# A change to a kernel

A Trainium2 kernel in raw Bass. Each change is traced through the code before it is run; then its result is given, and at the end why.

## The inputs

From the reference program:

~~~python
kernel_name = 'mk_flamingo_gated_d2_seqx_r8_8fa4c2'
~~~

The reference program's inputs, by name, type and shape:

~~~text
x: float32 [4, 256, 128]
ctx_1024: float32 [4, 1601, 128]
itok_BxSx64_0_2047: int32 [4, 256, 64]
g_xattn: float32 [2]
g_ffn: float32 [2]
L0_xattn_W_q: float32 [128, 128]
L0_xattn_W_kv_down: float32 [128, 128]
L0_xattn_W_kv_up: float32 [256, 128]
L0_xattn_W_out: float32 [128, 128]
L0_ffn_W1: float32 [128, 512]
L0_ffn_b1: float32 [512]
L0_ffn_quantum_phases: float32 [512]
L0_ffn_quantum_weights_real: float32 [512]
L0_ffn_quantum_weights_imag: float32 [512]
L0_ffn_W2: float32 [512, 128]
L0_ffn_b2: float32 [128]
L1_xattn_Wq: float32 [128, 1024]
L1_xattn_bq: float32 [1024]
L1_xattn_Wk: float32 [128, 1024]
L1_xattn_bk: float32 [1024]
L1_xattn_Wv: float32 [128, 1024]
L1_xattn_bv: float32 [1024]
L1_xattn_Wo: float32 [1024, 128]
L1_xattn_bo: float32 [128]
L1_xattn_ln_gamma: float32 [128]
L1_xattn_ln_beta: float32 [128]
L1_ffn_w_gate: int32 [384, 128]
L1_ffn_w_up: int32 [384, 128]
L1_ffn_w_down: int32 [128, 384]
~~~

## The kernel

This version passes the check below. Parts that the changes do not touch are left out, as marked.

~~~python
from contextlib import ExitStack
import numpy as np
import concourse.bass as bass
from concourse import mybir
F32 = mybir.dt.float32
F32R = mybir.dt.float32r
BF16 = mybir.dt.bfloat16
I32 = mybir.dt.int32
ALU = mybir.AluOpType
ACT = mybir.ActivationFunctionType
AX = mybir.AxisListType
P = 128
B, SQ, SKV = 4, 256, 1601
ROWS = B * SQ
NT = ROWS // P
QT = SQ // P
EPS = 1e-5
# ... lines 18 to 23 stand in the diff
GW = GH * HD0
NEVER = -1e30
BLOCKS = -(-SKV // KEYS0)
H1, HD1 = 16, 64
PAIRS = H1 // 2
IT = B * PAIRS
SCALE1 = HD1 ** -0.5
NK = -(-SKV // P)
TK = SKV // NK
LASTK = SKV - (NK - 1) * TK
SPAD = SKV + 1
CHUNK = [(0, 402), (402, 400), (802, 400), (1202, 400)]
NC = len(CHUNK)
MAXAT = [(5, 1), (5, 2), (6, 0), (6, 1), (6, 2), (7, 0), (7, 1), (7, 2), (8, 0), (8, 1), (8, 2),
         (9, 0), (9, 1), (9, 2), (10, 0), (10, 1)]
VG = -(-NK // 4)
PACK = 3 * P + 2
PACKO = P + 1
F0, FC0 = 512, 4
F1, FC1 = 384, 3
MAGIC = 1.5 * 2.0 ** 23
TWO_PI_HI = 6.28125
TWO_PI_LO = 2 * np.pi - 6.28125
PI_DOWN = 3.1415925
def program(nc, x, ctxT, ctx0, idx, gates, wq4, wk4, select, wdT, wvT, woT, w1, b1, theta, wre, wim, w2, b2,
            wqkv, wout, bo, gamma, beta, wgT, wupT, wdnT, out):
    with ExitStack() as stack:
        def sb(name, shape, dt=F32):
            return stack.enter_context(nc.sbuf_tensor(name, shape, dt))
        def sem(name):
            return stack.enter_context(nc.semaphore(name))
        early = ExitStack()
        def eb(name, shape, dt=F32):
            return early.enter_context(nc.sbuf_tensor(name, shape, dt))
        X = sb("X", [P, NT, P])
        XN = sb("XN", [P, NT, P])
        XNT = sb("XNT", [P, ROWS])
        stats = sb("stats", [P, NT, 6])
        mv = sb("mv", [P, NT, 2])
        std = sb("std", [P, NT])
        rstd = sb("rstd", [P, NT])
        ident = sb("ident", [P, P])
        identb = sb("identb", [P, P], BF16)
        gate = sb("gate", [P, 4])
        graw = sb("graw", [P, 4])
        flag = sb("flag", [1, 1], I32)
        W1 = sb("W1", [P, F0])
        W2 = sb("W2", [P, FC0, P])
        fcol = sb("fcol", [P, 4, FC0])
# ... lines 73 to 77 left out
        Y = sb("Y", [P, NT, P])
# ... lines 79 to 82 left out
        K0 = eb("K0", [P, GROUPS, B * KEYS0], F32R)
        V0 = eb("V0", [P, B * KT0, P])
# ... lines 85 to 88 left out
        idxi = eb("idxi", [P, NT, PICK], I32)
        idxf = eb("idxf", [P, NT, PICK])
# ... lines 91 to 103 left out
        O0T = eb("O0T", [P, P])
        flags = eb("flags", [P, 4])
        flagrow = eb("flagrow", [1, P])
        away = eb("away", [P, NT, PICK])
# ... lines 108 to 144 left out
        PS = stack.enter_context(nc.psum_tensor("PS", [P, 8, 512], F32))
# ... lines 146 to 148 left out
        s_const0, s_const = sem("const_cleared"), sem("const_ready")
# ... lines 150 to 158 left out
        s_oh, s_cnt, s_c1, s_log, s_nv, s_mask = (sem(n) for n in (
            "onehot_ready", "counts_ready", "count1_ready", "log_ready", "never_ready", "mask_ready"))
        s_qm = sem("masked_q_ready")
        s_s0, s_t0, s_nb, s_p0, s_pt, s_pts, s_o0, s_rec, s_on0, s_ot, s_ots, s_y0 = (
# ... lines 163 to 200 left out
        def all_blocks(engine, before, tile_start, block, tile_end, after=lambda: None):
            with engine.If(outside(engine) >= 1):
                before()
                with engine.Fori(0, B) as b:
# ... lines 205 to 210 left out
                after()
# ... lines 212 to 223 left out
        def ln_vector(v, k, src, dst):
            for t in range(NT):
                v.bn_stats(stats[:, t, :], src[:, t, :]).then_inc(s_ln, 1)
            v.wait_ge(s_ln, 2 * NT * k + NT)
            for t in range(NT):
                v.bn_aggr(mv[:, t, :], stats[:, t, :]).then_inc(s_ln, 1)
            v.wait_ge(s_ln, 2 * NT * (k + 1))
# ... lines 231 to 234 left out
            for t in range(NT):
                v.tensor_scalar(dst[:, t, :], src[:, t, :], mv[:, t, 0:1], rstd[:, t:t + 1],
                                ALU.subtract, ALU.mult).then_inc(s_xn, 1)
        def ln_scalar(a, k):
            a.wait_ge(s_var, k + 1)
            a.activation(std[:, :], std[:, :], ACT.Sqrt).then_inc(s_std, 1)
        def transpose_tensor(pe, k, ln):
            pe.wait_ge(s_xn, NT * (ln + 1))
            for n in range(2):
                if k:
                    pe.wait_ge(s_xnt, 2 * k)
                for t in range(4 * n, 4 * n + 4):
                    last = pe.transpose(PS[:, 6 + n, (t % 4) * P:(t % 4 + 1) * P], XN[:, t, :],
                                        ident[:, :])
                last.then_inc(s_tp, 1)
        def transpose_scalar(a, k):
            for n in range(2):
                a.wait_ge(s_tp, 2 * k + n + 1)
                a.activation(XNT[:, 512 * n:512 * (n + 1)], PS[:, 6 + n, :], ACT.Copy)\
                    .then_inc(s_xnt, 1)
        @block.sync
        def _(sp):
# ... lines 257 to 259 left out
            sp.dma_start(C0.rearrange("p (b k) -> p b k", b=B),
# ... lines 261 to 277 left out
            def reload():
                sp.wait_ge(s_x0, NT)
# ... lines 280 to 317 left out
            sp.wait_ge(s_xn, 2 * NT)
# ... lines 319 to 322 left out
            for b in range(B):
# ... lines 324 to 338 left out
            sp.wait_ge(s_x0, NT * 4)
# ... lines 340 to 342 left out
        def _(pool):
# ... lines 344 to 347 left out
            pool.wait_ge(s_const0, 2)
            for m in (ident, identb):
                pool.affine_select(out=m[:, :], in_=m[:, :], compare_op=ALU.not_equal, fill=1.0,
                                   base=0, pattern=[[-1, P]], channel_multiplier=1)\
                    .then_inc(s_const, 1)
            pool.wait_ge(s_const, 2)
            pool.wait_ge(s_w0, 16 * 7)
            pool.wait_ge(s_prol, 4 * GROUPS)
            masked_q(pool, 0, 0).then_inc(s_qm, 1)
            pool.wait_ge(s_qm, 1)
            masked_q(pool, 1, 1).then_inc(s_qm, 1)
            with pool.Fori(1, NT // 2) as j:
                for u in range(2):
                    pool.wait_ge(s_s0, 8 * (2 * j + u - 1))
                    pool.wait_ge(s_qm, 2 * j + u)
                    masked_q(pool, 2 * j + u, u).then_inc(s_qm, 1)
            pool.wait_ge(s_xn, 2 * NT)
            for n in range(8):
                pool.wait_ge(s_red, n + 1)
                if n:
                    pool.wait_ge(s_dv, n)
                pool.tensor_scalar(ff[:, n % 3, 2, :], ff[:, n % 3, 1, :], PI_DOWN, -PI_DOWN, ALU.min,
                                   ALU.max).then_inc(s_dv, 1)
            pool.wait_ge(s_dv, 8)
            pool.memset(KB[HD1:, :, :, :].bitcast(F32), 0.0).then_inc(s_ones, 1)
            pool.wait_ge(s_ones, 1)
            pool.memset(QB[HD1:, :, :, :].bitcast(F32), 0.0).then_inc(s_ones, 1)
            pool.wait_ge(s_ones, 2)
            pool.memset(VH[:, :, :, :, HD1:].bitcast(F32), 1.0).then_inc(s_ones, 1)
            pool.wait_ge(s_ones, 3)
            pool.memset(VL[:, :, :, :, HD1:].bitcast(F32), 0.0).then_inc(s_ones, 1)
            pool.wait_ge(s_ones, 4)
            pool.memset(KB[HD1:HD1 + 2, :, :, :].bitcast(F32), 1.0).then_inc(s_ones, 1)
            def low_part(i, u, kt):
                n = NK * i + kt
                pool.wait_ge(s_pr, n + 1)
                if not (isinstance(n, int) and n < 2):
                    pool.wait_ge(s_pvl, n - 1)
                m = TK if kt < NK - 1 else LASTK
                c = (u + kt) % 2
                pool.tensor_tensor(PL[0:m, c, :], PR[0:m, c, :], PH[0:m, c, :].bitcast(F32),
                                   ALU.subtract).then_inc(s_pl, 1)
            for kt in range(NK):
                low_part(0, 0, kt)
            with pool.Fori(0, IT // 2 - 1) as j:
                for u in (1, 0):
                    for kt in range(NK):
                        low_part(2 * j + 2 - u, u, kt)
            for kt in range(NK):
# ... lines 397 to 407 stand in the diff
                        pe.wait_ge(s_proe, n - 5)
                    else:
                        pe.wait_ge(s_prol, n - 7 if last_what == "k" else n - 9)
                if n == 2:
                    pe.wait_ge(s_proe, 2)
                if what == "q" and g == half == 0:
                    pe.wait_ge(s_xnt, 2)
                if what == "v":
                    for t in range(4 * half, 4 * half + 4):
                        last = pe.matmul(PS[:, bank, (t % 4) * P:(t % 4 + 1) * P],
                                         CKV[:, t * P:(t + 1) * P], w0[:, 1, :], start=True, stop=True)
                else:
                    weights, source = {"c": (w0[:, 0, :], C0), "k": (wk[:, g, :], CKV),
                                       "q": (wq[:, g, :], XNT[:, :])}[what]
                    last = pe.matmul(PS[:, bank, :], weights, source[:, cols], start=True, stop=True)
                last.then_inc(s_pro, 1)
# ... lines 424 to 433 stand in the diff
            def scores0(t, b, u, hp):
                n = 8 * t + hp
                if hp == 0:
                    pe.wait_ge(s_qm, t + 1)
                if not (isinstance(n, int) and n < 2):
                    pe.wait_ge(s_t0, n - 1)
                for r in range(2):
                    last = pe.matmul(PS[:, hp % 2, r * KEYS0:(r + 1) * KEYS0],
                                     QM[:, u, 2 * hp + r, :],
                                     K0[:, (2 * hp + r) // GH, bass.ds(b * KEYS0, KEYS0)],
                                     start=True, stop=True)
                last.then_inc(s_s0, 1)
            def turn0(t, hp):
                n = 8 * t + hp
                pe.wait_ge(s_p0, n + 1)
                if not (isinstance(n, int) and n < 2):
                    pe.wait_ge(s_pts, n - 1)
                for r in range(2):
                    for kt in range(KT0):
                        c = (r * KT0 + kt) * P
                        last = pe.transpose(PS[:, 2 + hp % 2, c:c + P],
                                            P0[:, hp % 2, r, kt * P:(kt + 1) * P], ident[:, :])
                last.then_inc(s_pt, 1)
            def out0(t, b, hp):
                pe.wait_ge(s_pts, 8 * t + hp + 1)
                half = hp // 4
                if hp % 4 == 0 and not (isinstance(t, int) and t + half == 0):
                    pe.wait_ge(s_on0, 2 * t + half)
                for r in range(2):
                    h = 2 * (hp % 4) + r
                    for kt in range(KT0):
                        last = pe.matmul(PS[:, 4 + h // 4, (h % 4) * P:(h % 4 + 1) * P],
                                         P0T[:, hp % 2, r, kt, :], V0[:, bass.ds(b * KT0 + kt, 1), :]
# ... lines 467 to 502 stand in the diff
                pe.matmul(PS[:, 0, 0:KEYS0], w0[:, 0, :], GC[:, :], start=True, stop=True)\
                    .then_inc(g_ckv, 1)
                pe.wait_ge(g_ckvs, n + 1)
                for g in range(GROUPS):
                    pe.matmul(PS[:, 2 + g // 2, (g % 2) * KEYS0:(g % 2 + 1) * KEYS0], wk[:, g, :],
                              GCKV[:, :], start=True, stop=True)
                for kt in range(KT0):
                    last = pe.matmul(PS[:, 1, kt * P:(kt + 1) * P], GCKV[:, kt * P:(kt + 1) * P],
                                     w0[:, 1, :], start=True, stop=True)
                last.then_inc(g_kv, 1)
                pe.wait_ge(g_oh, n + 1)
                for k in range(PICK):
                    last = pe.matmul(PS[:, 6, 0:KEYS0], identb[:, :], onehot[:, k, :],
                                     start=(k == 0), stop=(k == PICK - 1))
                last.then_inc(g_cnt, 1)
                pe.wait_ge(g_kvs, n + 1)
                pe.wait_ge(g_kl, n + 1)
                pe.wait_ge(g_qm, t + 1)
                for hp in range(8):
                    if hp:
                        pe.wait_ge(g_t, 8 * n + hp)
                    for r in range(2):
                        last = pe.matmul(PS[:, 0, r * KEYS0:(r + 1) * KEYS0], QM[:, 0, 2 * hp + r, :],
                                         K0[:, (2 * hp + r) // GH, 0:KEYS0], start=True, stop=True)
                    last.then_inc(g_s, 1)
                pe.wait_ge(g_p, n + 1)
                for hp in range(8):
                    for r in range(2):
                        for kt in range(KT0):
                            c = (r * KT0 + kt) * P
                            last = pe.transpose(PS[:, 1, c:c + P],
                                                ALLP[:, 2 * hp + r, kt * P:(kt + 1) * P], ident[:, :])
                    last.then_inc(g_pt, 1)
                    pe.wait_ge(g_pts, 8 * n + hp + 1)
                    for r in range(2):
                        h = 2 * hp + r
                        for kt in range(KT0):
                            last = pe.matmul(PS[:, 2 + h // 4, (h % 4) * P:(h % 4 + 1) * P],
                                             P0T[:, 0, r, kt, :], V0[:, kt, :],
                                             start=(kt == 0), stop=(kt == KT0 - 1))
                    last.then_inc(g_o, 1)
            def project(t):
                pe.wait_ge(g_norm, t + 1)
                pe.transpose(PS[:, 7, 0:P], O0[:, :, :].rearrange("p h e -> p (h e)"), ident[:, :])\
                    .then_inc(g_ot, 1)
                pe.wait_ge(g_ots, t + 1)
                pe.matmul(PS[:, 7, P:2 * P], O0T[:, :], w0[:, 2, :], start=True, stop=True)\
                    .then_inc(g_y, 1)
# ... lines 551 to 576 left out
            def side(s, u):
# ... lines 578 to 586 left out
                def k(c):
                    def go():
# ... lines 589 to 591 left out
                        elif c == 1:
# ... lines 593 to 600 left out
                def v(g):
                    def go():
                        if g == 0:
                            pe.wait_ge(s_kl, NC * s + NC)
                        elif g == 1:
# ... lines 606 to 691 left out
            def step(i, u, first=False, last=False):
                after = {(n, place): [] for n in range(NK) for place in range(3)}
                if not last:
                    q, k, v, m, rows = side(i + 1, 1 - u)
                    after[0, 0] = [q]
                    for c in range(NC):
                        after[c, 2] = [k(c)]
                    for g in range(VG):
                        after[8 + g, 2] = [v(g)]
                    for n, at in enumerate(MAXAT):
                        after[at].append(m(n))
                    after[NK - 2, 2].append(rows)
                    after[NK - 1, 2].append(lambda: scores(i + 1, 1 - u, 0))
                if not first:
                    after[6, 0].insert(0, lambda: project_pair(i - 1, 1 - u))
                for kt in range(NK):
                    if kt + 1 < NK:
                        scores(i, u, kt + 1)
                    for piece in after[kt, 0]:
                        piece()
                    values_high(i, u, kt, 0)
                    for piece in after[kt, 1]:
# ... lines 714 to 716 left out
                        values_low(i, u, kt - 1)
                    for piece in after[kt, 2]:
                        piece()
                values_low(i, u, NK - 1)
            pe.wait_ge(s_ones, 5)
            pe.wait_ge(s_ct, 32)
            q, k, v, m, rows = side(0, 0)
            q()
            for c in range(NC):
                k(c)()
            for g in range(VG):
                v(g)()
            for n in range(16):
                m(n)()
            rows()
            scores(0, 0, 0)
            step(0, 0, first=True)
            with pe.Fori(0, IT // 2 - 1) as j:
                step(2 * j + 1, 1)
                step(2 * j + 2, 0)
            step(IT - 1, 1, last=True)
            project_pair(IT - 1, 1)
            transpose_tensor(pe, 3, 4)
            pe.wait_ge(s_xnt, 8)
            pe.wait_ge(s_wf, 1)
            def down(n):
                c, half = n // 2, n % 2
                pe.wait_ge(s_ht, n + 1)
                for t in range(4 * half, 4 * half + 4):
                    last = pe.matmul(PS[:, 4 + half, (t % 4) * P:(t % 4 + 1) * P],
                                     AT[:, c, t * P:(t + 1) * P],
                                     wf[:, 2 * F1 + c * P:2 * F1 + (c + 1) * P],
                                     start=(c == 0 and t % 4 == 0), stop=(c == FC1 - 1),
                                     skip_group_check=True)
                if c == FC1 - 1:
                    last.then_inc(s_fy, 1)
            for n in range(2 * FC1):
                c, half = n // 2, n % 2
                if n >= 2:
                    pe.wait_ge(s_ht, n - 1)
                pe.matmul(PS[:, n % 2, :], wf[:, c * P:(c + 1) * P], XNT[:, 512 * half:512 * half + 512],
                          start=True, stop=True)
                pe.matmul(PS[:, 2 + n % 2, :], wf[:, F1 + c * P:F1 + (c + 1) * P],
                          XNT[:, 512 * half:512 * half + 512], start=True, stop=True).then_inc(s_g, 1)
                if n >= 2:
                    down(n - 2)
            for n in range(2 * FC1 - 2, 2 * FC1):
                down(n)
        @block.scalar
# ... lines 766 to 774 stand in the diff
                       "v": V0[:, :, :].rearrange("p t n -> p (t n)")[:, cols]}[what]
                a.activation(dst, PS[:, n % 6, :], ACT.Copy).then_inc(s_proe, 1)
            def log_counts(t):
                a.wait_ge(s_c1, t + 1)
                a.activation(logc[:, :], count1[:, :], ACT.Ln).then_inc(s_log, 1)
            def exps0(t, u, hp):
                n = 8 * t + hp
                a.wait_ge(s_nb, n + 1)
                if not (isinstance(n, int) and n < 2):
                    a.wait_ge(s_pt, n - 1)
                if hp == 0 and not (isinstance(t, int) and t < 2):
                    a.wait_ge(s_rec, 2 * t - 2)
                for r in range(2):
                    h = 2 * hp + r
                    last = a.activation(P0[:, hp % 2, r, :], T0[:, hp % 2, r, :], ACT.Exp,
                                        bias=nb0[:, h:h + 1], accum_out=sum0[:, u, h:h + 1])
                last.then_inc(s_p0, 1)
            def store0(t, hp):
                n = 8 * t + hp
                a.wait_ge(s_pt, n + 1)
                if not (isinstance(n, int) and n < 2):
# ... lines 796 to 817 stand in the diff
                a.wait_ge(g_kv, n + 1)
                for half in range(2):
                    a.activation(K0[:, 2 * half:2 * half + 2, 0:KEYS0],
                                 PS[:, 2 + half, :].rearrange("p (g k) -> p g k", g=2), ACT.Copy)
                a.activation(V0[:, 0:KT0, :].rearrange("p t n -> p (t n)"), PS[:, 1, 0:KEYS0],
                             ACT.Copy).then_inc(g_kvs, 1)
                a.wait_ge(g_c1, n + 1)
                a.activation(logc[:, :], count1[:, :], ACT.Ln).then_inc(g_log, 1)
                a.wait_ge(g_best, n + 1)
                a.activation(gshrink[:, 1, :], gshrink[:, 0, :], ACT.Exp).then_inc(g_shr, 1)
                for h in range(H0):
                    last = a.activation(ALLP[:, h, :], ALLP[:, h, :], ACT.Exp, bias=gneg[:, h:h + 1],
                                        accum_out=gpart[:, h:h + 1])
                last.then_inc(g_p, 1)
                for hp in range(8):
                    a.wait_ge(g_pt, 8 * n + hp + 1)
                    if hp:
                        a.wait_ge(g_o, 8 * n + hp)
                    a.activation(P0T[:, 0, :, :, :].rearrange("p r k n -> p (r k n)"), PS[:, 1, :],
                                 ACT.Copy).then_inc(g_pts, 1)
            def turned(t):
                a.wait_ge(g_ot, t + 1)
                a.activation(O0T[:, :], PS[:, 7, 0:P], ACT.Copy).then_inc(g_ots, 1)
            all_blocks(a, nothing, nothing, block, turned)
            ln_scalar(a, 1)
            a.wait_ge(s_th, 2)
            a.activation(trig[:, 4:6, :], trig[:, 2:4, :], ACT.Sin).then_inc(s_ths, 1)
            transpose_scalar(a, 1)
            a.wait_ge(s_th, 3)
            for n in range(10):
                if n < 8:
                    f, u = n // 2, n % 3
                    a.wait_ge(s_h, n + 1)
                    if n >= 3:
                        a.wait_ge(s_act, n - 2)
                    a.activation(ff[:, u, 0, :], PS[:, n % 2, :], ACT.Identity,
                                 bias=fcol[:, 0, f:f + 1]).then_inc(s_hid, 1)
                    a.activation(ff[:, u, 1, :], PS[:, n % 2, :], ACT.Identity, scale=0.1,
                                 bias=trig[:, 8, f:f + 1]).then_inc(s_hid, 1)
                if 1 <= n < 9:
                    a.wait_ge(s_dv, n)
                    a.activation(ff[:, (n - 1) % 3, 3, :], ff[:, (n - 1) % 3, 2, :], ACT.Sin)\
                        .then_inc(s_sin, 1)
                if n >= 2:
                    m = n - 2
                    a.wait_ge(s_q, m + 1)
                    a.activation(AT[:, m // 2, 512 * (m % 2):512 * (m % 2) + 512], ff[:, m % 3, 4, :],
                                 ACT.Relu).then_inc(s_act, 1)
            ln_scalar(a, 2)
            transpose_scalar(a, 2)
            def side(s, u):
# ... lines 869 to 886 left out
                def v(g):
                    def go():
# ... lines 889 to 891 left out
                        a.activation(VH[0:m, u, k0:k1, :, 0:HD1],
                                     PS[0:m, 6 + g % 2, 0:(k1 - k0) * P]
                                     .rearrange("p (k h d) -> p k h d", h=2, d=HD1), ACT.Copy)\
# ... lines 895 to 914 left out
            def step(i, u, first=False, last=False):
# ... lines 916 to 923 left out
                if not first:
                    pieces[5].append(lambda: add_bv(i - 1, 1 - u))
                for kt in range(NK):
                    exps(i, u, kt)
                    for piece in pieces[kt]:
                        piece()
            q, k, v = side(0, 0)
            q()
            for c in range(NC):
                k(c)()
            for g in range(VG):
                v(g)()
            step(0, 0, first=True)
            with a.Fori(0, IT // 2 - 1) as j:
                step(2 * j + 1, 1)
                step(2 * j + 2, 0)
            step(IT - 1, 1, last=True)
            add_bv(IT - 1, 1)
            ln_scalar(a, 3)
            ln_scalar(a, 4)
            transpose_scalar(a, 3)
            for n in range(2 * FC1):
                a.wait_ge(s_g, n + 1)
                if n >= 2:
                    a.wait_ge(s_ht, n - 1)
                a.activation(ff[:, n % 2, 0, :], PS[:, n % 2, :], ACT.Silu).then_inc(s_gs, 1)
        @block.vector
        def _(v):
            v.wait_ge(s_iota, 1)
            v.tensor_copy(iota[:, :], iota_i[:, :]).then_inc(s_idxf, 1)
            v.wait_ge(s_idx, 16)
            v.tensor_copy(idxf[:, :, :], idxi[:, :, :]).then_inc(s_idxf, 1)
            v.wait_ge(s_x, 16)
            ln_vector(v, 0, X, XN)
            v.wait_ge(s_idxf, 2)
            v.tensor_reduce(flags[:, 0:1], idxf[:, :, :], AX.XY, ALU.max)
            v.tensor_reduce(flags[:, 1:2], idxf[:, :, :], AX.XY, ALU.min).then_inc(g_step, 1)
            v.wait_ge(g_step, 1)
            v.tensor_scalar(flags[:, 3:4], flags[:, 1:2], -1.0, KEYS0 - 1.0, ALU.mult, ALU.add)\
                .then_inc(g_step, 1)
            v.wait_ge(g_step, 2)
            v.tensor_tensor(flags[:, 2:3], flags[:, 0:1], flags[:, 3:4], ALU.max).then_inc(s_range, 1)
            v.wait_ge(s_w0, 16 * 7)
            for n, (what, g, half) in enumerate(JOBS):
                if what in "kq":
                    v.wait_ge(s_proe, n + 1)
                    cols = slice(512 * half, 512 * half + 512)
                    which, dst = (GH, K0[:, g, cols]) if what == "k" else \
                        (GH + 1, Q0[:, g, cols].bitcast(F32R))
                    v.scalar_tensor_tensor(dst, dst.bitcast(F32), sel[:, which:which + 1],
# ... lines 974 to 993 stand in the diff
                                       ALU.mult, ALU.add).then_inc(s_mask, 1)
            def max0(t, u, hp, more):
                n = 8 * t + hp
                if hp == 0:
                    v.wait_ge(s_mask, t + 1)
# ... lines 999 to 1006 stand in the diff
                                                  mask[:, u, :], SCALE0, -3e38, ALU.add, ALU.max,
                                                  mx0[:, 2 * hp + r:2 * hp + r + 1])
                last.then_inc(s_t0, 1)
                v.wait_ge(s_t0, n + 1)
                v.tensor_scalar(nb0[:, 2 * hp:2 * hp + 2], mx0[:, 2 * hp:2 * hp + 2], -1.0, None,
                                ALU.mult).then_inc(s_nb, 1)
            def norm0(t, u, half):
                v.wait_ge(s_p0, 8 * t + 4 * half + 4)
                v.reciprocal(rec0[:, 8 * half:8 * half + 8], sum0[:, u, 8 * half:8 * half + 8])\
                    .then_inc(s_rec, 1)
                v.wait_ge(s_rec, 2 * t + half + 1)
                v.wait_ge(s_o0, 8 * t + 4 * half + 4)
                if half == 0 and not (isinstance(t, int) and t == 0):
                    v.wait_ge(s_ot, t)
                own = PS[:, 4:6, :].rearrange("p b n -> p (b n)")
                own = bass.AP(own.tensor, own.offset + 64 * half, [own.ap[0], [P + HD0, 8], [1, HD0]])
                v.tensor_tensor(O0[:, 8 * half:8 * half + 8, :], own,
                                rec0[:, 8 * half:8 * half + 8].rearrange("p (h o) -> p h o", o=1)
                                .to_broadcast([P, 8, HD0]), ALU.mult).then_inc(s_on0, 1)
            def add0(t):
                v.wait_ge(s_y0, t + 1)
# ... lines 1028 to 1045 stand in the diff
            v.tensor_scalar(flagrow[0:1, 1:2], flagrow[0:1, 0:1], KEYS0 - 0.5, None, ALU.is_gt)\
                .then_inc(g_step, 1)
# ... lines 1048 to 1058 stand in the diff
            def done(ins, count):
                ins.then_inc(g_step, 1)
                v.wait_ge(g_step, count)
            def true_picks():
                done(v.tensor_scalar(away[:, :, :], idxf[:, :, :], 0.0, float(SKV), ALU.is_lt,
                                     ALU.mult), 5)
                done(v.tensor_tensor(idxf[:, :, :], idxf[:, :, :], away[:, :, :], ALU.add), 6)
                done(v.tensor_scalar(idxf[:, :, :], idxf[:, :, :], SKV - 1.0, 0.0, ALU.min,
                                     ALU.max), 7)
                v.wait_ge(g_xl, 16)
            def tile_start(t):
                masked_q(v, t, 0).then_inc(g_qm, 1)
                v.tensor_scalar(gbest[:, 1, :], mx0[:, :], 0.0, -3e38, ALU.mult, ALU.add)
                v.memset(gsum[:, :], 0.0).then_inc(g_step, 1)
                v.memset(gacc[:, :, :], 0.0).then_inc(g_step, 1)
                v.tensor_scalar(gidx[:, :], idxf[:, bass.ds(t, 1), :].rearrange("p o k -> p (o k)"),
                                float(KEYS0), None, ALU.add).then_inc(g_step, 1)
            def block(b, t, j, n):
                base = t * PER_TILE + SO_FAR + TILE_STEPS + j * BLOCK_STEPS
                v.wait_ge(g_step, base)
                v.tensor_scalar(gidx[:, :], gidx[:, :], float(KEYS0), None, ALU.subtract)\
                    .then_inc(g_go, 1)
                v.wait_ge(g_go, n + 1)
                for k in range(PICK):
                    last = v.tensor_scalar(onehot[:, k, :], iota[:, :], gidx[:, k:k + 1], None,
                                           ALU.is_equal)
                last.then_inc(g_oh, 1)
                v.wait_ge(g_kvs, n + 1)
                for half in range(2):
                    high = K0[:, 2 * half:2 * half + 2, 0:KEYS0]
                    last = v.scalar_tensor_tensor(high, high.bitcast(F32), sel[:, GH:GH + 1],
                                                  PS[:, 2 + half, :]
                                                  .rearrange("p (g k) -> p g k", g=2),
                                                  ALU.mult, ALU.add)
                last.then_inc(g_kl, 1)
                v.wait_ge(g_cnt, n + 1)
                v.tensor_scalar(count1[:, :], PS[:, 6, 0:KEYS0], 1.0, None, ALU.max).then_inc(g_c1, 1)
                v.tensor_scalar(never[:, :], PS[:, 6, 0:KEYS0], 0.5, NEVER, ALU.is_lt, ALU.mult)\
                    .then_inc(g_nv, 1)
                v.wait_ge(g_log, n + 1)
                v.wait_ge(g_nv, n + 1)
                v.scalar_tensor_tensor(mask[:, 0, :], logc[:, :], 1.0 / SCALE0, never[:, :],
                                       ALU.mult, ALU.add).then_inc(g_mask, 1)
                v.wait_ge(g_mask, n + 1)
                for hp in range(8):
                    v.wait_ge(g_s, 8 * n + hp + 1)
                    v.tensor_tensor(ALLP[:, 2 * hp:2 * hp + 2, :],
                                    PS[:, 0, :].rearrange("p (r k) -> p r k", k=KEYS0),
                                    mask[:, 0:1, :].to_broadcast([P, 2, KEYS0]), ALU.add)\
# ... lines 1108 to 1144 left out
            v.wait_ge(s_x0, NT)
            all_blocks(v, true_picks, tile_start, block, tile_end, lambda: v.wait_ge(g_x, NT))
# ... lines 1147 to 1205 left out
            v.wait_ge(s_x0, 2 * NT)
            ln_vector(v, 2, X, XN)
            v.wait_ge(s_row, 16 * 3)
            v.wait_ge(s_xn, 3 * NT)
            v.tensor_tensor(Y[:, :, :], XN[:, :, :], rowv[:, 0:1, :].to_broadcast([P, NT, P]), ALU.add)\
# ... lines 1211 to 1300 left out
            def step(i, u, b_prev, first=False, last=False):
# ... lines 1302 to 1313 left out
                if not first:
# ... lines 1315 to 1331 left out
            step(0, 0, 0, first=True)
            with v.Fori(0, B - 1) as b:
# ... lines 1334 to 1336 left out
            with v.Fori(0, PAIRS // 2 - 1) as j:
                step(PAIRS * (B - 1) + 2 * j + 1, 1, B - 1)
                step(PAIRS * (B - 1) + 2 * j + 2, 0, B - 1)
            step(IT - 1, 1, B - 1, last=True)
# ... lines 1341 to 1343 left out
            add_pair(IT - 1, B - 1)
            v.wait_ge(s_ya, IT)
            ln_vector(v, 3, Y, Y)
            v.wait_ge(s_xn, 4 * NT)
            v.tensor_tensor(Y[:, :, :], Y[:, :, :], rowv[:, 1:2, :].to_broadcast([P, NT, P]),
                            ALU.mult).then_inc(s_yl, 1)
            v.wait_ge(s_yl, 1)
            v.tensor_tensor(Y[:, :, :], Y[:, :, :], rowv[:, 2:3, :].to_broadcast([P, NT, P]),
                            ALU.add).then_inc(s_yg, 1)
            v.wait_ge(s_yg, 1)
            v.scalar_tensor_tensor(X[:, :, :], Y[:, :, :], gate[:, 1:2], X[:, :, :],
                                   ALU.mult, ALU.add).then_inc(s_x0, NT)
            v.wait_ge(s_x0, 3 * NT)
# ... lines 1357 to 1363 left out
def kernel(**inputs):
# ... lines 1365 to 1376 left out
    arrays = {
        "x": g["x"].reshape(ROWS, P),
        "ctxT": _np.concatenate([ctxT, ctxT[:, :, -1:]], axis=2),
        "ctx0": _np.concatenate([ctxT, _np.zeros((B, P, BLOCKS * KEYS0 - SKV), ctxT.dtype)], axis=2),
# ... lines 1381 to 1406 left out
    return r.results[0]["out_0"].reshape(B, SQ, P)
~~~

## The check

Each version is built for the chip and then run in the instruction-level simulator with its race detector on. The run must end, and the outputs must be finite and agree with the reference within bounds. A version can fail by a data race, a semaphore race, a deadlock, NaN or inf, wrong values, a read of memory that it has not written, or a refusal by the build. The simulator fills memory that was never written with NaN and refuses most reads of bytes that still belong to an earlier tile. The race detector takes semaphore waits and drains, with what follows from them, as order. Queue order serves between TensorE's matmuls and transposes, except in the row-tile case below; on another engine it does not order a compute instruction's write after an earlier compute instruction's read, whatever the distance. It also counts as data races, when nothing orders them, two engines on one PSUM bank and 32-partition quadrant, reads included; two matmuls from different row tiles of one tiling mode into one bank and quadrant; and two Pool instructions in which different Q7 cores both read or both write the same 16 partitions, the cores being counted from each operand's start partition. A wait on an engine's compute instruction covers its earlier compute instructions. Most reads of SBUF or PSUM bytes last written under another tensor's name are refused, padding included.

## Change 1, to the kernel above

~~~diff
--- before.py
+++ after.py
@@ -18,6 +18,8 @@
 PI = float(np.pi)
 H0, HD0, PICK, KEYS0 = 16, 8, 64, 256
 KT0 = KEYS0 // P
+PARTS = [range(0, 11), range(11, 22), range(22, 33), range(33, 44), range(44, 54), range(54, 64)]
+NP = len(PARTS)
 SCALE0 = HD0 ** -0.5
 GROUPS = 4
 GH = H0 // GROUPS
@@ -397,11 +399,12 @@
                 low_part(IT - 1, 1, kt)
         @block.tensor
         def _(pe):
-            pe.wait_ge(s_const, 2)
-            transpose_tensor(pe, 0, 0)
             pe.wait_ge(s_w0, 16 * 7)
             for n, (what, g, half) in enumerate(JOBS):
                 bank, cols = n % 6, slice(512 * half, 512 * half + 512)
+                if n == 6:
+                    pe.wait_ge(s_const, 2)
+                    transpose_tensor(pe, 0, 0)
                 if n >= 6:
                     last_what = JOBS[n - 6][0]
                     if last_what in "cv":
@@ -424,10 +427,10 @@
             pe.wait_ge(s_proe, len(JOBS))
             pe.wait_ge(s_prol, 4 * GROUPS)
             def count_part(t, part):
-                pe.wait_ge(s_oh, 8 * t + part + 1)
+                pe.wait_ge(s_oh, NP * t + part + 1)
                 if part == 0 and not (isinstance(t, int) and t == 0):
                     pe.wait_ge(s_nv, t)
-                for k in range(8 * part, 8 * part + 8):
+                for k in PARTS[part]:
                     last = pe.matmul(PS[:, 6, 0:KEYS0], identb[:, :], onehot[:, k, :],
                                      start=(k == 0), stop=(k == PICK - 1))
                 last.then_inc(s_cnt, 1)
@@ -467,36 +470,48 @@
                                          .rearrange("p o n -> p (o n)"),
                                          start=(kt == 0), stop=(kt == KT0 - 1))
                 last.then_inc(s_o0, 1)
-            def tail0(t):
+            def turn_out0(t):
                 pe.wait_ge(s_on0, 2 * t + 2)
                 if not (isinstance(t, int) and t == 0):
                     pe.wait_ge(s_x0, t)
                 pe.transpose(PS[:, 7, 0:P], O0[:, :, :].rearrange("p h e -> p (h e)"), ident[:, :])\
                     .then_inc(s_ot, 1)
+            def project0(t):
                 pe.wait_ge(s_ots, t + 1)
                 pe.matmul(PS[:, 7, P:2 * P], O0T[:, :], w0[:, 2, :], start=True, stop=True)\
                     .then_inc(s_y0, 1)
-            def attend0(t, b, u, more):
-                scores0(t, b, u, 0)
+            def attend0(t, u, batch, before=None, after=None):
                 for hp in range(8):
                     if hp < 7:
-                        scores0(t, b, u, hp + 1)
-                    if more:
+                        scores0(t, batch, u, hp + 1)
+                    elif after is not None:
+                        scores0(t + 1, after, 1 - u, 0)
+                    if after is not None and hp < NP:
                         count_part(t + 1, hp)
-                    turn0(t, hp)
                     if hp:
-                        out0(t, b, hp - 1)
-                out0(t, b, 7)
-                tail0(t)
-            for part in range(8):
+                        turn0(t, hp)
+                        out0(t, batch, hp - 1)
+                    else:
+                        if before is not None:
+                            out0(t - 1, before, 7)
+                        turn0(t, hp)
+                    if before is not None and hp == 1:
+                        turn_out0(t - 1)
+                    if before is not None and hp == 2:
+                        project0(t - 1)
+            for part in range(NP):
                 count_part(0, part)
             pe.wait_ge(s_range, 1)
             pe.transpose(PS[0:1, 7, 0:P], flags[:, 2:3], ident[:, :]).then_inc(s_rrow, 1)
-            attend0(0, 0, 0, True)
+            scores0(0, 0, 0, 0)
+            attend0(0, 0, 0, after=0)
             with pe.Fori(0, NT // 2 - 1) as j:
-                attend0(2 * j + 1, j, 1, True)
-                attend0(2 * j + 2, j + 1, 0, True)
-            attend0(NT - 1, B - 1, 1, False)
+                attend0(2 * j + 1, 1, j, before=j, after=j + 1)
+                attend0(2 * j + 2, 0, j + 1, before=j, after=j + 1)
+            attend0(NT - 1, 1, B - 1, before=B - 1)
+            out0(NT - 1, B - 1, 7)
+            turn_out0(NT - 1)
+            project0(NT - 1)
             def block(b, t, j, n):
                 pe.wait_ge(g_go, n + 1)
                 pe.wait_ge(g_ctx, 16 * n + 16)
@@ -766,9 +781,10 @@
         def _(a):
             a.wait_ge(s_gate, 16)
             a.activation(gate[:, :], graw[:, :], ACT.Tanh).then_inc(s_tanh, 1)
-            ln_scalar(a, 0)
-            transpose_scalar(a, 0)
             for n, (what, g, half) in enumerate(JOBS):
+                if n == 6:
+                    ln_scalar(a, 0)
+                    transpose_scalar(a, 0)
                 a.wait_ge(s_pro, n + 1)
                 cols = slice(512 * half, 512 * half + 512)
                 dst = {"c": CKV[:, cols], "k": K0[:, g, cols], "q": Q0[:, g, cols].bitcast(F32R),
@@ -796,22 +812,29 @@
                     a.wait_ge(s_o0, n - 1)
                 a.activation(P0T[:, hp % 2, :, :, :].rearrange("p r k n -> p (r k n)"),
                              PS[:, 2 + hp % 2, :], ACT.Copy).then_inc(s_pts, 1)
-            def attend0(t, u, more):
-                exps0(t, u, 0)
+            def store_out0(t):
+                a.wait_ge(s_ot, t + 1)
+                a.activation(O0T[:, :], PS[:, 7, 0:P], ACT.Copy).then_inc(s_ots, 1)
+            def attend0(t, u, first=False, last=False):
                 for hp in range(8):
                     if hp < 7:
                         exps0(t, u, hp + 1)
+                    elif not last:
+                        exps0(t + 1, 1 - u, 0)
                     store0(t, hp)
-                a.wait_ge(s_ot, t + 1)
-                a.activation(O0T[:, :], PS[:, 7, 0:P], ACT.Copy).then_inc(s_ots, 1)
-                if more:
-                    log_counts(t + 1)
+                    if hp == 1 and not first:
+                        store_out0(t - 1)
+                    if hp == 6 and not last:
+                        log_counts(t + 1)
+            a.preload_act_table_set("natural_log_exp_and_others")
             log_counts(0)
-            attend0(0, 0, True)
+            exps0(0, 0, 0)
+            attend0(0, 0, first=True)
             with a.Fori(0, NT // 2 - 1) as j:
-                attend0(2 * j + 1, 1, True)
-                attend0(2 * j + 2, 0, True)
-            attend0(NT - 1, 1, False)
+                attend0(2 * j + 1, 1)
+                attend0(2 * j + 2, 0)
+            attend0(NT - 1, 1, last=True)
+            store_out0(NT - 1)
             def block(b, t, j, n):
                 a.wait_ge(g_ckv, n + 1)
                 a.activation(GCKV[:, :], PS[:, 0, 0:KEYS0], ACT.Copy).then_inc(g_ckvs, 1)
@@ -974,20 +997,21 @@
                                            PS[:, n % 6, :], ALU.mult, ALU.add).then_inc(s_prol, 1)
             def picks(t, part):
                 if not (isinstance(t, int) and t == 0):
-                    v.wait_ge(s_cnt, 8 * t - 7 + part)
-                for k in range(8 * part, 8 * part + 8):
+                    v.wait_ge(s_cnt, NP * t - NP + 1 + part)
+                for k in PARTS[part]:
                     last = v.tensor_scalar(onehot[:, k, :], iota[:, :], idxf[:, t, k:k + 1]
                                            if isinstance(t, int) else
                                            idxf[:, bass.ds(t, 1), k:k + 1].rearrange("p o n -> p (o n)"),
                                            None, ALU.is_equal)
                 last.then_inc(s_oh, 1)
-            def count_mask(t, u):
-                v.wait_ge(s_cnt, 8 * t + 8)
+            def read_counts(t):
+                v.wait_ge(s_cnt, NP * t + NP)
                 if not (isinstance(t, int) and t == 0):
                     v.wait_ge(s_mask, t)
                 v.tensor_scalar(count1[:, :], PS[:, 6, 0:KEYS0], 1.0, None, ALU.max).then_inc(s_c1, 1)
                 v.tensor_scalar(never[:, :], PS[:, 6, 0:KEYS0], 0.5, NEVER, ALU.is_lt, ALU.mult)\
                     .then_inc(s_nv, 1)
+            def make_mask(t, u):
                 v.wait_ge(s_log, t + 1)
                 v.wait_ge(s_nv, t + 1)
                 v.scalar_tensor_tensor(mask[:, u, :], logc[:, :], 1.0 / SCALE0, never[:, :],
@@ -999,8 +1023,12 @@
                 v.wait_ge(s_s0, n + 1)
                 if not (isinstance(n, int) and n < 2):
                     v.wait_ge(s_p0, n - 1)
-                if more:
+                if more and hp < NP:
                     picks(t + 1, hp)
+                if more and hp == NP:
+                    read_counts(t + 1)
+                if more and hp == NP + 1:
+                    make_mask(t + 1, 1 - u)
                 for r in range(2):
                     last = v.tensor_tensor_reduce(T0[:, hp % 2, r, :],
                                                   PS[:, hp % 2, r * KEYS0:(r + 1) * KEYS0],
@@ -1028,18 +1056,19 @@
                 xt = X[:, bass.ds(t, 1), :].rearrange("p o n -> p (o n)")
                 v.scalar_tensor_tensor(xt, PS[:, 7, P:2 * P], gate[:, 0:1], xt, ALU.mult, ALU.add)\
                     .then_inc(s_x0, 1)
-            def attend0(t, u, more):
+            def attend0(t, u, first=False, last=False):
                 for hp in range(8):
-                    max0(t, u, hp, more)
+                    max0(t, u, hp, not last)
+                    if hp == 0 and not first:
+                        norm0(t - 1, 1 - u, 1)
+                    if hp == 3 and not first:
+                        add0(t - 1)
                     if hp == 5:
                         norm0(t, u, 0)
-                norm0(t, u, 1)
-                if more:
-                    count_mask(t + 1, 1 - u)
-                add0(t)
-            for part in range(8):
+            for part in range(NP):
                 picks(0, part)
-            count_mask(0, 0)
+            read_counts(0)
+            make_mask(0, 0)
             v.wait_ge(s_rrow, 1)
             v.tensor_reduce(flagrow[0:1, 0:1], PS[0:1, 7, 0:P], AX.X, ALU.max).then_inc(g_step, 1)
             v.wait_ge(g_step, 3)
@@ -1048,11 +1077,13 @@
             v.wait_ge(g_step, 4)
             v.tensor_copy(flag[0:1, 0:1], flagrow[0:1, 1:2]).then_inc(s_flag, 1)
             v.wait_ge(s_tanh, 1)
-            attend0(0, 0, True)
+            attend0(0, 0, first=True)
             with v.Fori(0, NT // 2 - 1) as j:
-                attend0(2 * j + 1, 1, True)
-                attend0(2 * j + 2, 0, True)
-            attend0(NT - 1, 1, False)
+                attend0(2 * j + 1, 1)
+                attend0(2 * j + 2, 0)
+            attend0(NT - 1, 1, last=True)
+            norm0(NT - 1, 1, 1)
+            add0(NT - 1)
             SO_FAR = 7
             TILE_STEPS, BLOCK_STEPS, END_STEPS = 3, 10, 1
             PER_TILE = TILE_STEPS + BLOCKS * BLOCK_STEPS + END_STEPS
~~~

### Trace

1. Hunks, in order.
 - PARTS/NP: 64 picks split into 6 parts.
 - PE prologue: `transpose_tensor(pe, 0, 0)` and the s_const wait move to n == 6; banks 6, 7.
 - count_part: s_oh thresholds and k ranges; bank 6, onehot, s_cnt.
 - PE attend0: tail0 split into turn_out0/project0, both delayed into the next tile together with `out0(t - 1, before, 7)`; scores0 of the next tile issued at hp 7; banks 0 to 5 and 7.
 - ACT prologue: ln_scalar/transpose_scalar move to n == 6; std, XNT.
 - ACT attend0: exps0 of the next tile at hp 7, store_out0 at hp 1, log_counts at hp 6, a table preload; P0, P0T, O0T, logc.
 - DVE picks: s_cnt threshold, k ranges. count_mask split into read_counts and make_mask; count1, never, mask, s_c1, s_nv, s_mask.
 - DVE max0: read_counts at hp 6, make_mask at hp 7.
 - DVE attend0: norm0 half 1 and add0 delayed into the next tile; last calls after the loop.

2. Parts. Sizes are 11, 11, 11, 11, 10, 10, total 64. Part 0 starts at k = 0 and part 5 ends at k = 63, so `start=(k == 0)` and `stop=(k == PICK - 1)` still fall once each. s_oh rises by 6 per tile: count_part(0, 5) waits for 6, count_part(1, 0) for 7, count_part(7, 5) for 48. These match the increments of picks.

3. Reuse of onehot. picks(1, 0) waits s_cnt >= 6 - 6 + 1 + 0 = 1, which is count_part(0, 0) finished; picks(1, 5) waits for 6. The same `PARTS[part]` is written as was read, so the slices agree.

4. Prologue move: can a q job come before n == 6 and wait for an XNT nobody has made? JOBS itself is not printed. The printed thresholds reveal it: a k job at index m = n - 6 has low-part ordinal n - 7 = m - 1, so k starts at 2 and two c jobs precede it. A q job has n - 9 = m - 3, so two more non-low jobs lie before q. With four groups and two halves, q starts at 12. `pe.wait_ge(s_xnt, 2)` thus comes after the transposes.

5. Does the move stall ACT and DVE? DVE's ln_vector(0) needs std from ACT, which now comes after ACT's jobs 0 to 5. Those wait s_pro 1 to 6. PE issues jobs 0 to 5 with only `s_w0` and, at n = 2, s_proe >= 2, which ACT's jobs 0 and 1 give. None needs DVE. Then std is made, XN follows, s_xn reaches 8, PE transposes into banks 6 and 7, and ACT copies to XNT. Job 6 then waits s_proe >= 1, and job 8 waits s_prol >= 1, which DVE reaches after its LN. No cycle. Count matmuls into bank 6 come after q's s_xnt wait, so ACT's reads of bank 6 are over.

6. First counts. DVE does picks(0, 0..5), then read_counts(0) waits s_cnt >= 6, incrementing s_c1 to 1 and s_nv to 1. ACT log_counts(0) takes s_c1 >= 1 and makes s_log = 1. make_mask(0, 0) waits s_log >= 1 and s_nv >= 1. s_mask = 1. The start holds.

7. Tile 0, DVE against ACT at the early pairs. ACT issues exps0(0, 0, 0), needing s_nb >= 1. Then attend0's hp loop issues exps0(hp + 1), needing s_nb >= hp + 2, before store0(hp). DVE max0(0, 0, hp) gives one s_nb each. For hp 0 to 5, max0 first does picks(1, hp), with s_cnt thresholds 1 to 6 already met. DVE's s_p0 >= n - 1 wait at hp = 5 is for exps0 of hp 3, already reachable. norm0(0, 0, 0) after hp 5 waits s_p0 >= 4 and s_o0 >= 4. PE issues out0(0, 3) at hp = 4, needing turn0(4) and thus s_p0 >= 5 and s_pts >= 4. ACT gives these from exps0(4) and store0(3). This closes.

8. hp = 6 on DVE. `read_counts(t + 1)` with t = 0 waits s_cnt >= 12. PE issues count_part(1, 5) at its hp = 5, before turn0(5), with s_oh >= 12 from picks(1, 5) in DVE's hp 5. Its preceding scores0(0, 6) waits s_t0 >= 5. Reachable. count1 is written, s_c1 = 2, s_nv = 2; s_mask >= 1 holds. The reduces for hp 6 follow, and s_nb becomes 7.

9. hp = 7 on DVE. Does the mask for tile 1 become available here? The order in max0 is: wait s_s0 >= 8, wait s_p0 >= 6, then `if more and hp == NP + 1: make_mask(t + 1, 1 - u)`, and only afterwards the two tensor_tensor_reduce, s_t0 and the s_nb increment. `more` is `not last`, which is True for tile 0. make_mask(1, 1) begins with `v.wait_ge(s_log, t + 1)`, that is s_log >= 2. At this point s_log is 1.

10. Where is the second s_log increment? In ACT's attend0, at hp == 6: first `exps0(t, u, hp + 1)`, which is exps0(0, 0, 7), then `store0(t, hp)`, and last `log_counts(t + 1)`. exps0(0, 0, 7) starts with `a.wait_ge(s_nb, n + 1)`, n = 7, so s_nb >= 8. s_nb is 7 after DVE's hp 6. The eighth increment is in max0(0, 0, 7), behind the make_mask wait of step 9.

11. The cycle is complete: DVE stands at s_log >= 2 before producing s_nb 8; ACT stands at s_nb >= 8 before producing s_log 2. A wait holds its engine's stream, and the Trainium skill's PSUM page describes the ScalarE and VectorE queues as strict FIFO, so log_counts cannot overtake exps0. The only printed increment of s_log is in log_counts, and the only one of s_nb is in max0. s_c1 = 2 is ready but ACT never gets to its wait.

12. Remaining places, briefly. mask[:, 1, :] has no earlier reader in tile 0. For later tiles the wait on s_t0 at the end of max0 would have ordered the reads. In the delayed tail, O0T and bank 7 are guarded by s_on0, s_ot, s_ots and `pe.wait_ge(s_x0, t)`. At hp 7, scores0(1, 0) into bank 0 waits s_t0 >= 7, so DVE's reduce of pair 6 there is done. `preload_act_table_set` is a builder method about which the Trainium skill does not say; its set name does exist and holds exp and ln.

13. Weighing. Nothing before tile 0's pair 7 shows a race or bad value. The circular wait there is fixed by program order on two engines and does not depend on timing. PE then waits at turn0(0, 7) for s_p0 >= 8, and everything behind stops. The forecast is a deadlock in the first tile of the first attention.

Verdict before the run: it deadlocks (chance of passing: 2 in 100).

### Result

The version deadlocked.

~~~text
DeadlockException: Deadlock detected!
simulate(): machine quiescent with 5 timeline(s) still parked — deadlock:
  Core 0: ACT waits for DVE, DVE waits for ACT.
  The program has branches, so an instruction said to be still to come may never run.
  Core 0: ACT is stuck at I-3676 (EventSemaphore, just before kernel.py:805): l0_negmax (Sem132) is 7 and must be >= 8. DVE I-4907 (TensorScalarPtr, kernel.py:1039) would add 1, but comes 6 instructions after I-4902, where DVE is stuck; 24 more instructions would add to it.
  Core 0: DVE is stuck at I-4902 (EventSemaphore, just before kernel.py:1017): log_ready (Sem126) is 1 and must be >= 2. ACT I-3683 (Activation, kernel.py:795) would add 1, but comes 5 instructions after I-3676, where ACT is stuck; 2 more instructions would add to it.
  Core 0: PE is stuck at I-1294 (EventSemaphore, just before kernel.py:457): l0_probs (Sem133) is 7 and must be >= 8. ACT I-3678 (Activation, kernel.py:805) would add 1, but comes 2 instructions after I-3676, where ACT is stuck; 24 more instructions would add to it.
  Core 0: PL is stuck at I-723 (RegisterAlu, just before kernel.py:221): l0_scores (Sem130) is 9 and must be >= 16. PE I-1323 (Matmult, kernel.py:444) would add 1, but comes 14 instructions after I-1294, where PE is stuck; 22 more instructions would add to it.
  Core 0: SP is stuck at I-133 (DMACopy, kernel.py:321): xn_ready (Sem115) is 8 and must be >= 16. DVE I-6401 (TensorScalarPtr, kernel.py:238) would add 1, but comes 648 instructions after I-4902, where DVE is stuck; 31 more instructions would add to it.
~~~

## Trying a fix

Step 11 found this cycle. ACT's `l0_negmax` (s_nb) 7, needing 8, is exps0(0, 0, 7); DVE's `log_ready` (s_log) 1, needing 2, is make_mask(1, 1). Log_counts must precede exps0 of pair 7; the end of hp 5 does that.

~~~diff
--- before.py
+++ after.py
@@ -825,5 +825,5 @@
                     if hp == 1 and not first:
                         store_out0(t - 1)
-                    if hp == 6 and not last:
+                    if hp == 5 and not last:
                         log_counts(t + 1)
             a.preload_act_table_set("natural_log_exp_and_others")
~~~

At hp 5 ACT has passed exps0 of pair 6, whose s_nb count follows read_counts(t + 1) on DVE, so s_c1 is available. log_counts then feeds make_mask before s_nb reaches 8. logc is safe: read_counts waits s_mask >= t + 1 before raising s_c1. The main risk is a fault in the delayed tails, hidden until now; their printed waits appear consistent. Chance of passing: 87 in 100.

The patched version passed the check.

The run confirms that `log_counts(t + 1)` at hp 5 cures the cycle and that the delayed tails pass as printed; the patched version was not run on a chip. No wait is added and no part of the change is lost; only ACT's log moves ahead of pair 7. That log_counts must precede exps0 of pair 7 holds for DVE's order as it stands; moving `make_mask(t + 1, 1 - u)` after pair 7's s_nb increment would break the same cycle (not run).

## Why change 1 failed

The deciding rule comes from the code and the message: an increment cannot arrive when it is queued behind a wait for something that the engine awaiting the increment issues only after its own wait. Each of the two streams held the other's increment in this way.

Before the change, `count_mask(t + 1, 1 - u)` came after all eight `max0` calls, so DVE had given every pair's s_nb before it waited for the log.

A chip would be harmed too (not run): the Trainium skill's page on debugging hangs lists unsatisfiable semaphore waits as a cause.

The trace in hindsight. Steps 9 to 11 decided it and hold, and step 13's stop of PE at `turn0(0, 7)` is in the message too. Step 4 inferred the unprinted JOBS from thresholds, and step 5 rested on left-out lines for where DVE waits on std; reaching tile 0's pair 7 showed that the moved prologue does not stall, and the pass supports the rest. The doubt in step 12 about `preload_act_table_set` is settled as far as the build and simulator go, since the patched version keeps the line. The trace named no second fault, and the run showed none.

To carry over. When a software-pipelined stage is moved inside another engine's per-pair loop, write out both engines' wait and increment order where it lands, and check that the increment awaited is not queued behind a wait for something that the waiting engine issues only after its own wait, such as that same pair's result.
